# A change to a kernel

A Trainium2 kernel in raw Bass. Each change is traced through the code before it is run; then its result is given, and at the end why.

## The inputs

From the reference program:

~~~python
kernel_name = 'mk_adaln_ffn_d2_seqx_r4_a8d78d'
~~~

The reference program's inputs, by name, type and shape:

~~~text
x: float32 [8, 512, 256]
itok_B_0_3: int32 [8]
itok_B_0_8: int32 [8]
L0_cond_lora_A: float32 [4, 16, 256]
L0_cond_lora_B: float32 [4, 256, 16]
L0_cond_lang_embed: float32 [4, 256]
L0_ffn_clip_x: float32 [1]
L0_ffn_clip_down: float32 [1]
L0_ffn_w_gate: float32 [704, 256]
L0_ffn_w_up: float32 [704, 256]
L0_ffn_w_down: float32 [256, 704]
L1_cond_W1: float32 [10, 256, 64]
L1_cond_b1: float32 [10, 64]
L1_cond_W2: float32 [10, 64, 256]
L1_cond_b2: float32 [10, 256]
L1_cond_gamma: float32 [10, 256]
L1_cond_beta: float32 [10, 256]
L1_ffn_Wr: float32 [256, 9]
L1_ffn_Wg: float32 [9, 256, 704]
L1_ffn_Wu: float32 [9, 256, 704]
L1_ffn_Wd: float32 [9, 704, 256]
~~~

## The kernel

This version passes the check below. Parts that the changes do not touch are left out, as marked.

~~~python
from contextlib import ExitStack
import concourse.bass as bass
from concourse import mybir
P = 128
T = 4096
H = 256
I = 704
NB = 8
E = 9
REG = T + P
TILES = T * 2 // P + E - 1
DUMMY = E * REG
ROWS = DUMMY + P
PAY = 260
EW = 4 * I + 6 * H
MAGIC = 12582912.0
ALU = mybir.AluOpType
ACT = mybir.ActivationFunctionType
F32 = mybir.dt.float32
BF16 = mybir.dt.bfloat16
I32 = mybir.dt.int32
F16 = mybir.dt.float16
AX = mybir.AxisListType.X
AXY = mybir.AxisListType.XY
RMAX = bass.bass_isa.ReduceOp.max
CW = [P] * 5 + [I - 5 * P]
PW = [2 * I, 2 * I, 6 * H]
EXPO = 0x7F800000
SLOT = 6 * H
class Queues:
    def __init__(self, nc, ctx):
        self.nc, self.ctx = nc, ctx
        self.lists = {k: [] for k in ("pe", "act", "dve", "pool", "sp")}
        self.sems, self.count = {}, {}
        self.seen = {k: {} for k in self.lists}
    def wait(self, eng, marks):
        for name, value in marks:
            if self.seen[eng].get(name, 0) < value:
                self.seen[eng][name] = value
                s = self.sems[name]
                self.lists[eng].append(lambda e, s=s, v=value: e.wait_ge(s, v))
    def put(self, eng, name, waits, build, by=1):
        self.wait(eng, [w for w in waits if w is not None])
        if name is None:
            self.lists[eng].append(build)
            return None
        if name not in self.sems:
            self.sems[name] = self.ctx.enter_context(self.nc.semaphore("s_" + name))
            self.count[name] = 0
        self.count[name] += by
        s = self.sems[name]
        self.lists[eng].append(lambda e: build(e).then_inc(s, by))
        return (name, self.count[name])
    def dma(self, eng, name, waits, build):
        return self.put(eng, name, waits, build, 16)
def build_program(nc, x, xT, id0, id1, loraA, loraB, emb, clips, wg, wu, wd, W1, b1, W2, b2, gam, bet,
                  Wr, Wg, Wu, Wd, out):
    ctx = ExitStack()
    with ctx:
        q = Queues(nc, ctx)
        put, dma = q.put, q.dma
        Ws = nc.dram_tensor("halves", (E, P, EW), F32, kind="Internal").ap()
        Xs = nc.dram_tensor("rows", (ROWS, PAY), F32, kind="Internal").ap()
        big = ctx.enter_context(nc.sbuf_tensor("big", [P, E * EW], F32))
        small = ctx.enter_context(nc.sbuf_tensor("small", [P, 14000], F32))
        ps = ctx.enter_context(nc.psum_tensor("ps", [P, 8, 512], F32))
        psf = ps[:, :, :].rearrange("p a b -> p (a b)")
        bigf = big[:, :]
        bigh = bigf.bitcast(F16)
        def carve(base, at, shape, dt=F32):
            n = 1
            for s in shape:
                n *= s
            words = n if dt not in (BF16, F16) else (n + 1) // 2
            v = base[:, at[0]:at[0] + words]
            at[0] += words
            if dt != F32:
                v = v.bitcast(dt)
            if dt in (BF16, F16):
                v = v[:, 0:n]
            if len(shape) == 2:
                v = v.rearrange("p (a b) -> p a b", a=shape[0])
            if len(shape) == 3:
                v = v.rearrange("p (a b c) -> p a b c", a=shape[0], b=shape[1])
            return v
# ... lines 86 to 92 left out
        RB = carve(small, a, [E])
# ... lines 94 to 107 left out
        cs = carve(small, a, [2, 6])
        mx = carve(small, a, [NB])
        hmx = carve(small, a, [NB])
        SD = carve(small, a, [H])
        wdT = carve(small, a, [6, H], BF16)
# ... lines 113 to 117 left out
        wsc = carve(small, a, [27])
        common = a[0]
        a = [common]
        xin = carve(small, a, [2, 2, 512])
        AT = carve(small, a, [NB, 32])
        BT = carve(small, a, [NB, H])
        embS = carve(small, a, [NB, 2])
        tT = carve(small, a, [2, 512])
        xq = carve(small, a, [2, 1024], BF16)
        wgT = carve(small, a, [2, 6 * P], BF16)
        wuT = carve(small, a, [2, 6 * P], BF16)
        sgb = carve(small, a, [4, 512])
        ub = carve(small, a, [2, 512])
        dg = carve(small, a, [P])
        assert a[0] <= 14000, a
        a = [common]
        W1S = carve(small, a, [3, P])
        b1S = carve(small, a, [3, 1])
        W2S = carve(small, a, [3, H])
        gS = carve(small, a, [3, H])
        bS = carve(small, a, [3, H])
        a7 = [7 * EW]
        hq = carve(big, a7, [2, 6, 256], BF16)
        x1 = carve(big, a7, [3, 512])
        x1T = carve(big, a7, [2, 512])
        assert a7[0] <= 8 * EW
        xk = carve(small, a, [2, 512])
        hT1 = carve(small, a, [2, 256])
        yb = carve(small, a, [2, 512])
        st6 = carve(small, a, [2, 2, 6])
        mv = carve(small, a, [2, 2, 2])
        vpe = carve(small, a, [2, 2])
        rstd = carve(small, a, [2, 2])
        pay = [carve(small, a, [4, PAY]) for _ in range(3)]
        lnT = carve(small, a, [2, 512])
        R = [carve(small, a, [4, E]) for _ in range(9)]
        RC = [carve(small, a, [4]) for _ in range(12)]
        OH = carve(small, a, [2, 36], BF16)
        posI = [carve(small, a, [2, 4], I32) for _ in range(3)]
        assert a[0] <= 14000, a
        a = [common]
        GE = carve(small, a, [TILES, E])
        GA = carve(small, a, [TILES, E])
        tt9 = [carve(small, a, [E]) for _ in range(6)]
        t72 = [carve(small, a, [TILES]) for _ in range(3)]
        baseI = carve(small, a, [E], I32)
        U = [carve(small, a, [TILES]) for _ in range(3)]
        tables = a[0]
        xs = [carve(small, a, [PAY]) for _ in range(9)]
        xh = [carve(small, a, [2, H], F16) for _ in range(3)]
        xsT = [carve(small, a, [4, P], F16) for _ in range(2)]
        sgE = [carve(small, a, [I]) for _ in range(2)]
        hid = [carve(small, a, [I]) for _ in range(2)]
        hh = [carve(small, a, [2 * I], F16) for _ in range(2)]
        ag = [common]
        hTE = [carve(small, ag, [11, P], F16), carve(small, a, [11, P], F16)]
        yw = [carve(small, a, [H]) for _ in range(3)]
        wt = [carve(small, a, [4]) for _ in range(4)]
        xc = [carve(small, a, [5]) for _ in range(6)]
        hc = [carve(small, a, [4]) for _ in range(4)]
        identh = carve(small, a, [P], F16)
        assert a[0] <= 14000, a
        hB = bigf[:, 0:8 * 3072].rearrange("p (b c n) -> p b c n", b=8, c=6)
        cT = bigf[:, 8 * 3072:8 * 3072 + 8192].rearrange("p (b c) -> p b c", b=8)
        stage = bigf[:, 8 * EW:8 * EW + 4352]
        stg = stage[:, 0:1536].rearrange("p (c n) -> p c n", c=6)
        stu = stage[:, 1536:3072].rearrange("p (c n) -> p c n", c=6)
        std = bigf[:, 32768:32768 + 1408].rearrange("p (c n) -> p c n", c=2)
        qg = stage[:, 3072:3072 + 768].bitcast(BF16).rearrange("p (c n) -> p c n", c=6)
        qd = stage[:, 0:704].bitcast(BF16).rearrange("p (c n) -> p c n", c=2)
        k0 = put("pool", "const", [], lambda e: e.memset(ident, 0.0))
        put("pool", "const", [], lambda e: e.memset(tri, 0.0))
        put("pool", "const", [], lambda e: e.memset(onesb, 1.0))
        put("pool", "const", [], lambda e: e.memset(onesf, 1.0))
        put("pool", "const", [], lambda e: e.memset(mhalf, -0.5))
        k0 = put("pool", "const", [], lambda e: e.memset(padT, 0.0))
        put("pool", "const", [k0], lambda e: e.affine_select(out=ident, in_=ident, compare_op=ALU.not_equal,
            fill=1.0, base=0, pattern=[[-1, P]], channel_multiplier=1))
        put("pool", "const", [], lambda e: e.affine_select(out=tri, in_=tri, compare_op=ALU.is_ge,
            fill=1.0, base=0, pattern=[[-1, P]], channel_multiplier=1))
        put("pool", "const", [], lambda e: e.iota(D4, [[0, 4], [-1, E]], base=E, channel_multiplier=0,
            allow_small_or_imprecise_dtypes=True))
        put("pool", "const", [], lambda e: e.iota(RB, [[REG, E]], base=0, channel_multiplier=0,
            allow_small_or_imprecise_dtypes=True))
        put("pool", "const", [], lambda e: e.iota(base, [[REG, E]], base=0, channel_multiplier=0,
            allow_small_or_imprecise_dtypes=True))
        put("pool", "const", [], lambda e: e.iota(io72, [[1, TILES]], base=0, channel_multiplier=0,
            allow_small_or_imprecise_dtypes=True))
        put("pool", "const", [], lambda e: e.iota(pcol, [[0, 1]], base=0, channel_multiplier=1,
            allow_small_or_imprecise_dtypes=True))
        k0 = put("pool", "const", [k0], lambda e: e.iota(padT[:, 259:260].bitcast(I32), [[0, 1]], base=T,
                 channel_multiplier=1))
        kid = put("pool", "const", [k0], lambda e: e.tensor_copy(identb, ident))
        for z in (wgT, wuT):
            kz = put("dve", "edge", [], lambda e, z=z: e.memset(z[:, :, I:6 * P], 0.0))
# ... lines 213 to 215 left out
        EARLY = 12
        hl, stored = {}, {}
        def slot_in(n):
            o = n * SLOT if n < EARLY else 8 * 3072 + ((n - EARLY) % 3) * SLOT
            return bigf[:, o:o + PW[pieces[n][1]]]
        def col(v, n):
            c = 3 * pieces[n][0] + pieces[n][1]
            return v[:, c:c + 1]
        def halves_out(n):
            e_, j = pieces[n]
            w = PW[j] // 2
            if n < EARLY:
                o = (EARLY + n % 4) * SLOT
                hi, lo = bigf[:, o:o + w], bigf[:, o + w:o + 2 * w]
            else:
                o = e_ * EW + j * I
                hi, lo = bigf[:, o:o + w], bigf[:, o + EW // 2:o + EW // 2 + w]
            return hi.bitcast(F16), lo.bitcast(F16)
        def half_load(n, waits):
            e_, j = pieces[n]
            v, nm = slot_in(n), f"hl{n % 6}"
            waits = [*waits, hl.get(("hi", n - 6)), hl.get(("lo", n - 6))]
            if j < 2:
                hl["in", n] = dma("sp", nm, waits, lambda e: e.dma_start(v, (Wg, Wu)[j][e_]))
            else:
                v3 = v.rearrange("p (c n) -> p c n", c=6)
                dma("sp", nm, waits, lambda e: e.dma_start(v3[:, 0:5, :], Wd[e_, 0:640].rearrange("(c p) n -> p c n", p=P)))
                for r in range(2):
                    hl["in", n] = dma("sp", nm, [], lambda e, r=r: e.dma_start(v3[64 * r:64 * r + 64, 5, :], Wd[e_, 640:704]))
        def half_sum(n, waits):
            v = slot_in(n)
            w = PW[pieces[n][1]]
            o = 7 * EW - 768
            junk = halves_out(n)[0] if n < EARLY else bigf[:, o:o + w // 2].bitcast(F16)
            m = put("act", "hsum", [hl["in", n], stored.get(n - 4) if n < EARLY else hl["sum", n - 1], *waits], lambda e: e.activation(
                junk, v, ACT.Abs, accum_out=col(wsum, n)))
            hl["sum", n] = m
            m = put("pool", "htop", [m], lambda e: e.partition_all_reduce(col(wtop, n), col(wsum, n), P, RMAX))
            hl["top", n] = m
        def pow2(name, waits, top, un, scl):
            m = put("dve", name, waits, lambda e: e.tensor_scalar(un.bitcast(I32), top.bitcast(I32), EXPO, None, ALU.bitwise_and))
            m = put("dve", name, [m], lambda e: e.tensor_scalar(un, un, 2.0 ** -100, 2.0 ** -14, ALU.max, ALU.mult))
            return put("dve", name, [m], lambda e: e.reciprocal(scl, un))
        def half_scale(n):
            hl["sc", n] = pow2("hsc", [hl["top", n]], col(wtop, n), col(wun, n), col(wsc, n))
        def half_hi(n, waits=()):
            hl["hi", n] = put("act", "hhi", [hl["sc", n], *waits], lambda e: e.activation(
                halves_out(n)[0], slot_in(n), ACT.Copy, scale=col(wsc, n)))
        def half_lo(n):
            e_, j = pieces[n]
            w = PW[j]
            hi, lo = halves_out(n)
            hl["lo", n] = m = put("dve", "hlo", [hl["hi", n]], lambda e: e.scalar_tensor_tensor(
                lo, slot_in(n), col(wsc, n), hi, ALU.mult, ALU.subtract))
            if j == 2:
                hl["lo", n] = m = put("dve", "hlo", [m], lambda e: e.tensor_copy(lo[64:128, 5 * H:6 * H], hi[64:128, 5 * H:6 * H]))
# ... lines 272 to 279 left out
        def load_w(name, dst, src):
            dma("sp", name, [], lambda e: e.dma_start(dst[:, 0:5, :], src[0:640].rearrange("(c p) h -> p c h", p=P)))
            return dma("sp", name, [], lambda e: e.dma_start(dst[0:64, 5, :], src[640:704]))
        lg = load_w("wg", stg, wg)
# ... lines 284 to 287 left out
        def load_x(b, waits):
            lx.append(dma("sp", f"xin{b % 2}", waits, lambda e: e.dma_start(
                xin[:, b % 2], xT[:, :, 512 * b:512 * b + 512].rearrange("c p n -> p c n"))))
# ... lines 291 to 298 left out
        for b in range(NB):
            def three(e, b=b):
                v = e.value_load(ids[0:1, b:b + 1], min_val=0, max_val=3)
                s = q.sems["lora"]
                e.dma_start(AT[:, b:b + 1, :], loraA[bass.ds(v, 1)].rearrange("a p k -> p a k")).then_inc(s, 16)
                e.dma_start(BT[0:16, b:b + 1, :], loraB[bass.ds(v, 1)].rearrange("a r d -> r a d")).then_inc(s, 16)
                return e.dma_start(embS[:, b:b + 1, :], emb[bass.ds(v, 1)].rearrange("a p k -> p a k"))
            if "lora" not in q.sems:
                q.sems["lora"] = ctx.enter_context(nc.semaphore("s_lora"))
# ... lines 308 to 314 left out
        lwr = dma("sp", "wr", [], lambda e: e.dma_start(WrS, Wr))
        lpad = dma("sp", "pad", [k0], lambda e: e.dma_start(out[T:T + P, :], padT[:, 0:H]))
        lpad = dma("sp", "pad", [k0], lambda e: e.dma_start(Xs[DUMMY:DUMMY + P, :], padT))
        def quant_w(j, st, n, qb, landed, free):
            m = put("dve", "wq", [landed, kedge], lambda e: e.tensor_reduce(swg[:, j, 0:n], st, AX, ALU.max,
                                                                            apply_absolute_value=True))
            m = put("dve", "wq", [m], lambda e: e.tensor_scalar(swg[:, j, 0:n], swg[:, j, 0:n], 1.0 / 127.0,
                                                                None, ALU.mult))
            m = put("dve", "wq", [m], lambda e: e.reciprocal(rwg[:, j, 0:n], swg[:, j, 0:n]))
            for c in range(n):
                k = put("dve", "wq", [m], lambda e, c=c: e.tensor_scalar(st[:, c, :], st[:, c, :], rwg[:, j, c:c + 1],
                                                                         MAGIC, ALU.mult, ALU.add))
            k = put("dve", "wq", [k], lambda e: e.tensor_scalar(st, st, MAGIC + 127.0, MAGIC - 128.0, ALU.min, ALU.max))
            return put("dve", "wq", [k, free], lambda e: e.tensor_scalar(qb, st, MAGIC, None, ALU.subtract))
# ... lines 329 to 366 left out
        for i in range(NB + 2):
# ... lines 368 to 392 left out
            if 1 <= i <= NB:
# ... lines 394 to 403 left out
                kmx = put("dve", "mx", [cdone[b]], lambda e, b=b: e.tensor_reduce(
                    mx[:, b:b + 1], cT[:, b, :], AX, ALU.max, apply_absolute_value=True))
        def scale(col, parts, mark, n):
            m = put("dve", "sc", [mark], lambda e: e.tensor_reduce(sc[:, col:col + 1], parts, AX, ALU.max))
            m = put("pool", "par", [m], lambda e: e.partition_all_reduce(sc[:, col + 1:col + 2], sc[:, col:col + 1], P, RMAX))
            m = put("dve", "sc", [m, ksig], lambda e: e.tensor_scalar(sc[:, col:col + 1], sc[:, col + 1:col + 2],
                                                                    sig[:, n:n + 1], 1.0 / 127.0, ALU.mult, ALU.mult))
            return put("dve", "sc", [m], lambda e: e.reciprocal(sc[:, col + 1:col + 2], sc[:, col:col + 1]))
# ... lines 412 to 415 left out
        S = 16
        first_done = [pc[NB - 1], tdone[NB - 1], cdone[NB - 1]]
        tk = {}
        def mk(kind, s):
            return tk[kind, s] if s >= 0 else None
        def load_l1(b):
            def params(e):
                v = e.value_load(ids[0:1, 8 + b:9 + b], min_val=0, max_val=9)
                r, s_ = b % 3, q.sems[f"par{b % 3}"]
                e.dma_start(W1S[:, r:r + 1, :], W1[bass.ds(v, 1)].rearrange("a p k -> p a k")).then_inc(s_, 16)
                e.dma_start(b1S[0:64, r:r + 1, :], b1[bass.ds(v, 1)].rearrange("a p k -> p a k")).then_inc(s_, 16)
                e.dma_start(W2S[0:64, r:r + 1, :], W2[bass.ds(v, 1)].rearrange("a p k -> p a k")).then_inc(s_, 16)
                e.dma_start(W2S[64:65, r, :], b2[bass.ds(v, 1)]).then_inc(s_, 16)
                e.dma_start(gS[:, r, :], gam[bass.ds(v, 1)].partition_broadcast(P)).then_inc(s_, 16)
                return e.dma_start(bS[:, r, :], bet[bass.ds(v, 1)].partition_broadcast(P))
            name = f"par{b % 3}"
            if name not in q.sems:
                q.sems[name] = ctx.enter_context(nc.semaphore("s_" + name))
                q.count[name] = 0
            q.count[name] += 80
            tk["par", b] = dma("sp", name, [*(first_done if b < 3 else []), mk("beta", 2 * b - 5)], params)
        def load_xk(s):
            tk["xk", s] = dma("sp", f"xk{s % 2}", [*(first_done if s < 2 else []), mk("x1", s - 2)], lambda e: e.dma_start(
                xk[:, s % 2, :].rearrange("p (t n) -> p t n", t=2),
                x[256 * s:256 * s + 256, :].rearrange("(t p) n -> p t n", p=P)))
# ... lines 441 to 447 left out
        def quant_x(b):
            m = put("act", "xm", [kx, cdone[b]], lambda e: e.activation(cT[:, b, :], cT[:, b, :], ACT.Copy, bias=MAGIC,
                                                                       scale=sc[:, 1:2]))
            m = put("dve", "xq", [m, gu_use.get(b - 2)], lambda e: e.tensor_scalar(
                xq[:, b % 2, :], cT[:, b, :], MAGIC + 127.0, MAGIC, ALU.min, ALU.subtract))
            xqd[b] = put("dve", "xq", [m], lambda e: e.tensor_scalar(xq[:, b % 2, :], xq[:, b % 2, :], -128.0, None,
                                                                     ALU.max))
        quant_x(0)
        n = 0
        for b in range(NB):
            for c in range(6):
                w, s = P, n % 4
                first = [kz, *halved, cdone[NB - 1], ev, ksd, tdone[NB - 1], xqd[b]]
                for j, wT in enumerate((wgT, wuT)):
                    for k in range(2):
                        m = put("pe", "gu", [*first, (sil if j == 0 else freeu).get(n - 4)],
                                lambda e, j=j, k=k, wT=wT, w=w, s=s, b=b, c=c: e.matmul(
                                    ps[0:w, 4 * j + s, :], wT[:, k, P * c:P * c + w],
                                    xq[:, b % 2, 512 * k:512 * k + 512], start=(k == 0), stop=(k == 1)))
                gu_use[b] = m
                sil[n] = put("act", "sil", [m, kcs, prod.get(n - 4)], lambda e, w=w, s=s, c=c: e.activation(
                    sgb[0:w, s, :], ps[0:w, s, :], ACT.Silu, scale=cs[0:w, 0, c:c + 1]))
                if c in (0, 2, 4):
                    freeu[n] = k = put("act", "ub", [m, kcs, prod.get(n - 4)], lambda e, s=s, c=c, n_=n // 2: e.activation(
                        ub[:, n_ % 2, :], ps[:, 4 + s, :], ACT.Copy, scale=cs[:, 1, c:c + 1]))
                    prod[n] = put("pool", "prodp", [k, sil[n]], lambda e, s=s, c=c, b=b, n_=n // 2: e.tensor_tensor(
                        hB[:, b, c, :], ub[:, n_ % 2, :], sgb[:, s, :], ALU.mult))
                    pooled = prod[n]
# ... lines 476 to 478 left out
                n += 1
                if c == 1 and b + 1 < NB:
                    quant_x(b + 1)
            khm = put("dve", "hmx", [prod[n - 1], pooled], lambda e, b=b: e.tensor_reduce(hmx[:, b:b + 1], hB[:, b], AXY, ALU.max,
                                                                                 apply_absolute_value=True))
        kh = scale(2, hmx, khm, 1)
        ksd = put("dve", "dg", [kh, ksd], lambda e: e.tensor_scalar(SD, SD, sc[:, 2:3], None, ALU.mult))
        l0 = [kh, gu_use[NB - 1], sil[n - 1]]
        wload = []
        def load_expert(e_, a, z, waits):
            at_ = pieces.index((e_, 0))
            wload.append(dma("sp", f"ew{len(wload)}", [*waits, *(stored[at_ + j] for j in range(3))],
                             lambda e: e.dma_start(bigf[:, e_ * EW + a:e_ * EW + z], Ws[e_][:, a:z])))
        def zone_free(n):
            e_, j = pieces[n]
            return None if e_ == 8 else mk("hq", 2 * ((e_ * EW + EW // 2 + j * I + PW[j] // 2 - 1) // 3072) + 1)
        def st_hy(s):
            v = hB[:, s // 2, :, 256 * (s % 2):256 * (s % 2) + 256]
            tk["hy", s] = put("act", "hy", [kh], lambda e: e.activation(v, v, ACT.Copy, bias=MAGIC, scale=sc[:, 3:4]))
        def st_hq(s):
            v = hB[:, s // 2, :, 256 * (s % 2):256 * (s % 2) + 256]
            m = put("dve", "hq", [mk("hy", s), mk("pd", s - 2), *l0], lambda e: e.tensor_scalar(
                hq[:, s % 2], v, MAGIC + 127.0, MAGIC, ALU.min, ALU.subtract))
            tk["hq", s] = put("dve", "hq", [m], lambda e: e.tensor_scalar(
                hq[:, s % 2], hq[:, s % 2], -128.0, None, ALU.max))
        def st_down(s):
            for t in range(2):
                for c in range(6):
                    w = CW[c]
                    tk["pd", s] = put("pe", "pd", [*l0, mk("hq", s), mk("x1", s - 2)], lambda e, t=t, c=c, w=w: e.matmul(
                        ps[:, s % 2, 256 * t:256 * t + 256], hq[0:w, s % 2, c, P * t:P * t + P], wdT[0:w, c, :],
                        start=(c == 0), stop=(c == 5)))
        def st_x1(s):
            v = x1[:, s % 3, :]
            m = put("dve", "x1", [mk("pd", s), ksd, mk("y", s - 3), mk("xst", s - 3)], lambda e: e.tensor_tensor(
                v.rearrange("p (t n) -> p t n", t=2), ps[:, s % 2, :].rearrange("p (t n) -> p t n", t=2),
                SD.rearrange("p (a n) -> p a n", a=1).to_broadcast([P, 2, H]), ALU.mult))
            tk["x1", s] = put("dve", "x1", [m, mk("xk", s)], lambda e: e.tensor_tensor(v, v, xk[:, s % 2, :], ALU.add))
        def st_xst(s):
            v = x1[:, s % 3, :]
            tk["xst", s] = dma("sp", f"xst{s % 3}", [tk["x1", s]], lambda e: e.dma_start(
                out[256 * s:256 * s + 256, :].rearrange("(t p) n -> p t n", p=P), v.rearrange("p (t n) -> p t n", t=2)))
        def st_px(s):
            for t in range(2):
                for k in range(2):
                    m = put("pe", "px", [tk["x1", s], mk("x1T", s - 1)], lambda e, t=t, k=k: e.transpose(
                        ps[:, 2, 256 * k + P * t:256 * k + P * t + P], x1[:, s % 3, 256 * t + P * k:256 * t + P * k + P], ident))
            tk["px", s] = m
        def st_x1T(s):
            tk["x1T", s] = put("act", "x1T", [mk("px", s), mk("hd", s - 2)], lambda e: e.activation(x1T[:, s % 2, :], ps[:, 2, :], ACT.Copy))
        def st_hd(s):
            b = s // 2
            for k in range(2):
                tk["hd", s] = put("pe", "hd", [mk("x1T", s), mk("par", b), mk("relu", s - 1)], lambda e, k=k: e.matmul(
                    ps[0:64, 3, 0:256], W1S[:, b % 3, 64 * k:64 * k + 64], x1T[:, s % 2, 256 * k:256 * k + 256],
                    start=(k == 0), stop=(k == 1)))
        def st_relu(s):
            b = s // 2
            tk["relu", s] = put("act", "relu", [tk["hd", s], mk("par", b), mk("ad", s - 2)], lambda e: e.activation(
                hT1[0:64, s % 2, :], ps[0:64, 3, 0:256], ACT.Relu, bias=b1S[0:64, b % 3, :]))
        def st_ad(s):
            b = s // 2
            for t in range(2):
                tk["ad", s] = put("pe", "ad", [tk["relu", s], kone, mk("par", b), mk("y", s - 1)], lambda e, t=t: e.matmul(
                    ps[:, 4, 256 * t:256 * t + 256], hT1[0:65, s % 2, P * t:P * t + P], W2S[0:65, b % 3, :],
                    start=True, stop=True))
        def st_ln(s):
            r = s % 2
            tk["y", s] = put("dve", "y", [tk["ad", s], mk("gam", s - 2)], lambda e: e.tensor_tensor(
                yb[:, r, :], ps[:, 4, :], x1[:, s % 3, :], ALU.add))
            for t in range(2):
                m = put("dve", "bn", [tk["y", s]], lambda e, t=t: e.bn_stats(st6[:, r, t, :], yb[:, r, 256 * t:256 * t + 256]))
            for t in range(2):
                m2 = put("dve", "bn", [m], lambda e, t=t: e.bn_aggr(mv[:, r, t, :], st6[:, r, t, :]))
            m = put("dve", "bn", [m2, mk("rstd", s - 2)], lambda e: e.tensor_scalar(vpe[:, r, :], mv[:, r, :, 1], 1e-5, None, ALU.add))
            tk["rstd", s] = put("pool", "rstd", [m, mk("nrm", s - 2)], lambda e: e.tensor_tensor(
                rstd[:, r, :], vpe[:, r, :], mhalf, ALU.pow))
        def st_nrm(s):
            r = s % 2
            for t in range(2):
                tk["nrm", s] = put("dve", "nrm", [mk("rstd", s)], lambda e, t=t: e.tensor_scalar(
                    yb[:, r, 256 * t:256 * t + 256], yb[:, r, 256 * t:256 * t + 256], mv[:, r, t, 0:1], rstd[:, r, t:t + 1],
                    ALU.subtract, ALU.mult))
        def st_aff(s):
            b, r = s // 2, s % 2
            pv = pay[b % 3][:, 2 * r:2 * r + 2, :]
            y3 = yb[:, r, :].rearrange("p (t n) -> p t n", t=2)
            g3 = gS[:, b % 3:b % 3 + 1, :].to_broadcast([P, 2, H])
            b3 = bS[:, b % 3:b % 3 + 1, :].to_broadcast([P, 2, H])
            tk["gam", s] = m = put("pool", "gam", [tk["nrm", s], mk("par", b), mk("sc", b - 3)], lambda e: e.tensor_tensor(
                pv[:, :, 0:H], y3, g3, ALU.mult))
            put("pool", "gam", [], lambda e: e.iota(pv[:, :, 259:260].bitcast(I32), [[P, 2], [0, 1]], base=256 * s,
                                                    channel_multiplier=1))
            tk["beta", s] = put("pool", "gam", [m], lambda e: e.tensor_tensor(pv[:, :, 0:H], pv[:, :, 0:H], b3, ALU.add))
        def st_pl(s):
            b, r = s // 2, s % 2
            pv = pay[b % 3][:, 2 * r:2 * r + 2, :]
            for t in range(2):
                for k in range(2):
                    m = put("pe", "pl", [tk["beta", s], mk("lnT", s - 1)], lambda e, t=t, k=k: e.transpose(
                        ps[:, 5, 256 * k + P * t:256 * k + P * t + P], pv[:, t, P * k:P * k + P], ident))
            tk["pl", s] = m
        def st_lnT(s):
            tk["lnT", s] = put("act", "lnT", [mk("pl", s), mk("lg", s - 2)], lambda e: e.activation(lnT[:, s % 2, :], ps[:, 5, :], ACT.Copy))
        def st_logit(s):
            b, r = s // 2, s % 2
            for t in range(2):
                o = 16 * (2 * r + t)
                for k in range(2):
                    tk["lg", s] = put("pe", "lg", [tk["lnT", s], lwr, mk("L", b - 1)], lambda e, t=t, k=k, o=o: e.matmul(
                        ps[:, 6, o:o + E], lnT[:, r, 256 * k + P * t:256 * k + P * t + P], WrS[:, k, :],
                        start=(k == 0), stop=(k == 1)))
        def bc(v):
            return v.rearrange("p (t a) -> p t a", a=1).to_broadcast([P, 4, E])
        def tt(name, waits, o, i0, i1, op):
            return put("dve", name, waits, lambda e: e.tensor_tensor(o, i0, i1, op))
        def red(name, waits, o, i0, op):
            return put("dve", name, waits, lambda e: e.tensor_reduce(o, i0, AX, op))
        def st_route(b):
            Lg, Eq, oh1, L2, oh2, dl, ex, pr, pos = R[0:9]
            m1, k1, m2, k2, Z, rz, p1, p2, ws, rws = RC[0:10]
            lv = ps[:, 6, 0:64].rearrange("p (t n) -> p t n", t=4)[:, :, 0:E]
            m = tk["L", b] = put("dve", "rt", [tk["lg", 2 * b + 1], mk("route", b - 1), mk("ex", b - 1)], lambda e: e.tensor_copy(Lg, lv))
            m = red("rt", [m], m1, Lg, ALU.max)
            mm = m
            m = tt("rt", [m], Eq, Lg, bc(m1), ALU.is_equal)
            md = tt("rt", [mm], dl, Lg, bc(m1), ALU.subtract)
            mex = tk["ex", b] = put("act", "ex", [md], lambda e: e.activation(ex, dl, ACT.Exp))
            m = tt("rt", [m], Eq, Eq, D4, ALU.mult)
            m = red("rt", [m], k1, Eq, ALU.max)
            mo1 = tt("rt", [m], oh1, D4, bc(k1), ALU.is_equal)
            m = put("dve", "rt", [mo1], lambda e: e.scalar_tensor_tensor(L2, oh1, -3.0e38, Lg, ALU.mult, ALU.add))
            m = red("rt", [m], m2, L2, ALU.max)
            m = tt("rt", [m], Eq, L2, bc(m2), ALU.is_equal)
            m = tt("rt", [m], Eq, Eq, D4, ALU.mult)
            m = red("rt", [m], k2, Eq, ALU.max)
            mo2 = tt("rt", [m], oh2, D4, bc(k2), ALU.is_equal)
            o3 = OH[:, b % 2, :].rearrange("p (t n) -> p t n", t=4)
            m = tt("rt", [mo2, mk("rk", b - 2)], o3, oh1, oh2, ALU.add)
            tk["oh", b] = m
            tk["mex", b] = mex
        def st_rank(b):
            put("pe", "rk", [tk["oh", b], mk("pos", b - 1)], lambda e: e.matmul(ps[:, 7, 0:36], tri, OH[:, b % 2, :], start=True, stop=True))
            tk["rk", b] = put("pe", "rk", [], lambda e: e.matmul(ps[:, 7, 64:100], onesb, OH[:, b % 2, :], start=True, stop=True))
        def st_route2(b):
            Lg, Eq, oh1, L2, oh2, dl, ex, pr, pos = R[0:9]
            m1, k1, m2, k2, Z, rz, p1, p2, ws, rws = RC[0:10]
            mex = tk["mex", b]
            m = red("rt", [mex], Z, ex, ALU.add)
            m = put("dve", "rt", [m], lambda e: e.reciprocal(rz, Z))
            m = tt("rt", [m], pr, ex, bc(rz), ALU.mult)
            ma = tt("rt", [m], Eq, pr, oh1, ALU.mult)
            mb = tt("rt", [m], dl, pr, oh2, ALU.mult)
            ma = red("rt", [ma], p1, Eq, ALU.add)
            mb = red("rt", [mb], p2, dl, ALU.add)
            m = tt("rt", [mb], ws, p1, p2, ALU.add)
            m = put("dve", "rt", [m], lambda e: e.reciprocal(rws, ws))
            pv = pay[b % 3]
            tt("rt", [m, mk("sc", b - 3)], pv[:, :, 256], p1, rws, ALU.mult)
            m = tt("rt", [], pv[:, :, 257], p2, rws, ALU.mult)
            for t in range(4):
                m = tt("rt", [tk["rk", b], m, k0], pos[:, t, :], ps[:, 7, 9 * t:9 * t + 9], base, ALU.add)
                m = tt("rt", [m], base, ps[:, 7, 64 + 9 * t:73 + 9 * t], base, ALU.add)
            tk["pos", b] = m
            ma = tt("rt", [m], Eq, pos, oh1, ALU.mult)
            mb = tt("rt", [m], dl, pos, oh2, ALU.mult)
            ma = red("rt", [ma], pv[:, :, 258], Eq, ALU.add)
            mb = red("rt", [mb], RC[10], dl, ALU.add)
            put("dve", "rt", [ma, mk("sc", b - 3)], lambda e: e.tensor_copy(posI[b % 3][:, 0, :], pv[:, :, 258]))
            tk["route", b] = put("dve", "rt", [mb], lambda e: e.tensor_copy(posI[b % 3][:, 1, :], RC[10]))
        def st_scatter(b, half):
            for t in range(2 * half, 2 * half + 2):
                for k in range(2):
                    tk["sc", b] = dma("pool", f"sc{b % 3}", [tk["route", b], tk["beta", 2 * b + 1]], lambda e, t=t, k=k:
                        e.indirect_dma_start(out=Xs[:, :], out_offset=bass.IndirectOffsetOnAxis(
                            ap=posI[b % 3][:, k, t:t + 1], axis=0), in_=pay[b % 3][:, t, :], in_offset=None))
        for i in range(S + 11):
            def at(lag, f):
                if 0 <= i - lag < S:
                    f(i - lag)
            def piece(lag, f, *more):
                if 0 <= i - lag < 27 - EARLY:
                    f(EARLY + i - lag, *more)
            rb, odd = divmod(i - 8, 2)
            at(1, st_hq)
            at(2, st_x1)
            at(5, st_nrm)
            at(4, st_ln)
            piece(3, half_lo)
            piece(2, half_scale)
            if 0 <= rb < NB:
                (st_route2 if odd else st_route)(rb)
            at(5, st_aff)
            sb, half = divmod(i - 9, 2)
            if 0 <= sb < NB:
                st_scatter(sb, half)
            at(3, st_hd)
            at(6, st_pl)
            at(1, st_down)
            at(2, st_px)
            at(3, st_relu)
            at(6, st_lnT)
            at(0, st_hy)
            at(2, st_x1T)
            piece(1, half_sum, [])
            if 0 <= i - 2 < 27 - EARLY:
                half_hi(EARLY + i - 2, [zone_free(EARLY + i - 2)])
            at(3, st_ad)
            at(6, st_logit)
            if not odd and 0 <= rb < NB:
                st_rank(rb)
            if 2 <= i < S:
                load_xk(i)
            at(2, st_xst)
            piece(0, half_load, [hl.get(("hi", EARLY + i - 3)), hl.get(("lo", EARLY + i - 3)), *l0, ev, xqd[NB - 1]])
            if i == S - 1:
                load_expert(4, 0, 4096, [mk("hq", 13)])
            if i == S + 1:
                load_expert(4, 4096, EW, [mk("hq", S - 1)])
            if i == S + 2:
                load_expert(5, 0, EW, [mk("hq", S - 1), hl["lo", 26]])
            if i == S + 4:
                load_expert(6, 0, EW, [hl["lo", 26]])
            if i == S + 5:
                load_expert(7, 0, EW, [tk["y", S - 1], tk["xst", S - 1], tk["pd", S - 1], tk["x1", S - 1]])
            b = (i - 5) // 2 + 3
            if i >= 6 and i % 2 == 0 and 3 <= b < NB:
                load_l1(b)
        last = NB - 1
        cond_done = [tk["route", last], tk["lg", S - 1], tk["rk", last], tk["ex", last], tk["lnT", S - 1],
                     tk["beta", S - 1], tk["ad", S - 1]]
        cnt, nt, cum, A9, one9, tmp = tt9
        e72, r72, _ = t72
        m = tt("tb", cond_done, cnt, base, RB, ALU.subtract)
        mI = put("dve", "tb", [], lambda e: e.tensor_copy(baseI, base))
        m1_ = put("dve", "tb", [], lambda e: e.memset(one9, 1.0))
        m = put("dve", "tb", [m], lambda e: e.tensor_scalar(tmp, cnt, 1.0 / 128, 127.0 / 256, ALU.mult, ALU.add))
        m = put("dve", "tb", [m], lambda e: e.tensor_scalar(nt, tmp, MAGIC, MAGIC, ALU.add, ALU.subtract))
        ma = put("dve", "tb", [m], lambda e: e.tensor_scalar(A9, nt, -128.0, float(REG), ALU.mult, ALU.add))
        m = put("dve", "tb", [m, m1_], lambda e: e.tensor_tensor_scan(cum, one9, nt, 0.0, ALU.mult, ALU.add))
        c72 = cum.rearrange("p (a n) -> p a n", a=1).to_broadcast([P, TILES, E])
        a72 = A9.rearrange("p (a n) -> p a n", a=1).to_broadcast([P, TILES, E])
        i72 = io72.rearrange("p (t a) -> p t a", a=1).to_broadcast([P, TILES, E])
        m = tt("tb", [m], GE, i72, c72, ALU.is_ge)
        mr = tt("tb", [m], GA, GE, a72, ALU.mult)
        me = red("tb", [m], e72, GE, ALU.add)
        mr = red("tb", [mr], r72, GA, ALU.add)
        me = put("dve", "tb", [me], lambda e: e.tensor_scalar(e72, e72, float(E - 1), float(2 * EW), ALU.min, ALU.mult))
        me = put("dve", "tb", [me], lambda e: e.tensor_copy(offI, e72))
        mr = put("dve", "tb", [mr], lambda e: e.scalar_tensor_tensor(r72, io72, 128.0, r72, ALU.mult, ALU.add))
        mr = put("dve", "tb", [mr], lambda e: e.tensor_scalar(rowF, r72, float(DUMMY), None, ALU.min))
        ms = put("dve", "tb", [mr], lambda e: e.tensor_scalar(slotF, rowF, pcol, None, ALU.add))
        tab = put("dve", "tb", [mr], lambda e: e.tensor_copy(rowI, rowF))
        for e_ in range(E):
            def padded(e, e_=e_):
                v = e.value_load(baseI[0:1, e_:e_ + 1], min_val=0, max_val=DUMMY - P)
                return e.dma_start(Xs[bass.ds(v, P), :], padT)
            lpad = dma("sp", "pad", [mI], padded)
        mg = me
        put("dve", "tu", [me], lambda e: e.tensor_scalar(GA[:, :, 0:1], GE[:, :, 0:1], -1.0, 1.0, ALU.mult, ALU.add))
        mg = tt("tu", [], GA[:, :, 1:E], GE[:, :, 0:E - 1], GE[:, :, 1:E], ALU.subtract)
        mg = put("dve", "tu", [mg], lambda e: e.tensor_copy(GA[:, :, E - 1], GE[:, :, E - 2]))
        w3 = wun.rearrange("p (n j) -> p j n", j=3)
# ... lines 742 to 747 left out
        def load_rows(t):
            def rows(e):
                v = e.value_load(rowI[0:1, t:t + 1], min_val=0, max_val=DUMMY)
                return e.dma_start(xs[t % 9], Xs[bass.ds(v, P), :])
            tk["xs", t] = dma("sp", f"xs{t % 9}", [tab, *rows_ready, mk("add", t - 9)], rows)
        def x_bound(t):
            tk["xa", t] = put("act", "xa", [mk("xs", t), mk("xp", t - 3), mk("xc", t - 6)], lambda e: e.activation(
                xh[t % 3][:, 0, :], xs[t % 9][:, 0:H], ACT.Abs, accum_out=xc[t % 6][:, 0:1]))
        def x_scale(t):
            c = xc[t % 6]
            tk["xsc", t] = pow2("xsc", [mk("xa", t), mk("sg", t - 6), mk("hid", t - 6)], c[:, 0:1], c[:, 1:2], c[:, 2:3])
            put("dve", "xc", [tk["xsc", t], mg], lambda e: e.tensor_scalar(c[:, 3:4], c[:, 1:2], U[0][:, t:t + 1], None, ALU.mult))
            tk["xc", t] = put("dve", "xc", [], lambda e: e.tensor_scalar(c[:, 4:5], c[:, 1:2], U[1][:, t:t + 1], None, ALU.mult))
        def x_hi(t):
            tk["xhi", t] = put("act", "xhi", [mk("xsc", t)], lambda e: e.activation(
                xh[t % 3][:, 0, :], xs[t % 9][:, 0:H], ACT.Copy, scale=xc[t % 6][:, 2:3]))
        def x_lo(t):
            tk["xlo", t] = put("dve", "xlo", [mk("xhi", t), mk("xp", t - 3)], lambda e: e.scalar_tensor_tensor(
                xh[t % 3][:, 1, :], xs[t % 9][:, 0:H], xc[t % 6][:, 2:3], xh[t % 3][:, 0, :], ALU.mult, ALU.subtract))
        psx = ps[:, 6, :].bitcast(F16)
        psh = psf[:, 2048:3072].bitcast(F16)
        def turn_rows(t):
            for k in range(4):
                tk["xp", t] = put("pe", "xp", [mk("xlo", t), mk("xhi", t), kidh, mk("xsT", t - 1)], lambda e, k=k: e.transpose(
                    psx[:, P * k:P * k + P], xh[t % 3][:, k // 2, P * (k % 2):P * (k % 2) + P], identh))
        def evac_rows(t):
            tk["xsT", t] = put("dve", "xsT", [mk("xp", t), mk("up", t - 2)], lambda e: e.tensor_copy(
                xsT[t % 2], psx[:, 0:4 * P].rearrange("p (k n) -> p k n", k=4)))
        off = {}
        def proj(t, j, free):
            def first(e):
                off[t] = e.value_load(offI[0:1, t:t + 1], min_val=0, max_val=(E - 1) * 2 * EW)
            if j == 0:
                put("pe", None, [tab], first)
            for h in range(2):
                for n, (k, xp, wp) in enumerate([(k, *c) for k in range(2) for c in ((0, 0), (0, 1), (1, 0))]):
                    m = put("pe", ("gate", "up")[j], [tk["xsT", t], free, *wload, hl["hi", 26], hl["lo", 26]], lambda e, h=h, k=k, xp=xp, wp=wp, n=n: e.matmul(
                        ps[:, 2 * j + h, 0:352], xsT[t % 2][:, 2 * xp + k, :],
                        bigh[:, bass.ds(off[t] + wp * EW + (2 * j + k) * I + 352 * h, 352)], start=(n == 0), stop=(n == 5)))
            tk[("gate", "up")[j], t] = m
        def silu(t):
            tk["sg", t] = put("act", "sg", [tk["gate", t], mk("xc", t), mk("hid", t - 2)], lambda e: e.activation(
                sgE[t % 2].rearrange("p (a n) -> p a n", a=2), ps[:, 0:2, 0:352], ACT.Silu, scale=xc[t % 6][:, 3:4]))
        def times(t):
            tk["hid", t] = put("dve", "hid", [mk("sg", t), mk("up", t), mk("hhi", t - 2), mk("hlo", t - 2)],
                               lambda e: e.scalar_tensor_tensor(
                hid[t % 2].rearrange("p (a n) -> p a n", a=2), ps[:, 2:4, 0:352], xc[t % 6][:, 4:5],
                sgE[t % 2].rearrange("p (a n) -> p a n", a=2), ALU.mult, ALU.mult))
        def h_bound(t):
            tk["ha", t] = put("act", "ha", [mk("hid", t), mk("hp", t - 2), mk("yw", t - 4)], lambda e: e.activation(
                hh[t % 2][:, 0:I], hid[t % 2], ACT.Abs, accum_out=hc[t % 4][:, 0:1]))
        def h_scale(t):
            c = hc[t % 4]
            tk["hsc2", t] = pow2("hsc2", [mk("ha", t), mk("yw", t - 4)], c[:, 0:1], c[:, 1:2], c[:, 2:3])
        def h_hi(t):
            tk["hhi", t] = put("act", "hhi2", [mk("hsc2", t)], lambda e: e.activation(
                hh[t % 2][:, 0:I], hid[t % 2], ACT.Copy, scale=hc[t % 4][:, 2:3]))
        def h_lo(t):
            for o, a_, b_ in ((I, 5 * P, I), (6 * P, 0, 5 * P)):
                tk["hlo", t] = put("dve", "hlo2", [mk("hhi", t), mk("hp", t - 2)], lambda e, o=o, a_=a_, b_=b_: e.scalar_tensor_tensor(
                    hh[t % 2][:, o:o + b_ - a_], hid[t % 2][:, a_:b_], hc[t % 4][:, 2:3], hh[t % 2][:, a_:b_],
                    ALU.mult, ALU.subtract))
        def turn_hid(t):
            for c in range(11):
                tk["hp", t] = put("pe", "hp", [mk("hhi", t), mk("hlo", t), mk("hTa", t - 1), mk("hTb", t - 1)], lambda e, c=c: e.transpose(
                    psh[:, P * c:P * c + P], hh[t % 2][:, P * c:P * c + P], identh))
        def evac_hid_a(t):
            tk["hTa", t] = put("act", "hTa", [mk("hp", t), mk("dn", t - 2), mg], lambda e: e.activation(
                hTE[t % 2][:, 0:8, :], psh[:, 0:1024].rearrange("p (c n) -> p c n", c=8), ACT.Copy))
        def evac_hid_b(t):
            tk["hTb", t] = put("dve", "hTb", [mk("hp", t), mk("dn", t - 2), mg], lambda e: e.tensor_copy(
                hTE[t % 2][:, 8:11, :], psh[:, 1024:1408].rearrange("p (c n) -> p c n", c=3)))
        def down(t):
            terms = [(P, 5, 1, 5)] + [(P, *x) for c in range(5) for x in ((c, 0, c), (c, 1, c), (6 + c, 0, c))] + [(64, 5, 0, 5)]
            for n, (w, hc_, wp, c) in enumerate(terms):
                tk["dn", t] = put("pe", "dn", [mk("hTa", t), mk("hTb", t), mk("yw", t - 1)], lambda e, n=n, w=w, hc_=hc_, wp=wp, c=c: e.matmul(
                    ps[:, 7, 0:H], hTE[t % 2][0:w, hc_, :], bigh[0:w, bass.ds(off[t] + wp * EW + 4 * I + H * c, H)],
                    start=(n == 0), stop=(n == len(terms) - 1)))
        def weigh(t):
            x_, w_ = xs[t % 9], wt[t % 4]
            put("dve", "w", [tk["xs", t], mk("yw", t - 4), ms], lambda e: e.scalar_tensor_tensor(
                w_[:, 0:1], x_[:, 258:259], slotF[:, t:t + 1], x_[:, 256:257], ALU.is_equal, ALU.mult))
            m = put("dve", "w", [], lambda e: e.scalar_tensor_tensor(
                w_[:, 1:2], x_[:, 258:259], slotF[:, t:t + 1], x_[:, 257:258], ALU.not_equal, ALU.mult))
            tk["w", t] = put("dve", "w", [m, mk("hsc2", t)], lambda e: e.tensor_scalar(
                w_[:, 2:3], w_[:, 0:1], w_[:, 1:2], hc[t % 4][:, 1:2], ALU.add, ALU.mult))
        def finish(t):
            tk["yw", t] = put("dve", "yw", [mk("w", t), tk["dn", t], mk("add", t - 3)], lambda e: e.tensor_scalar(
                yw[t % 3], ps[:, 7, 0:H], wt[t % 4][:, 2:3], U[2][:, t:t + 1], ALU.mult, ALU.mult))
            tk["add", t] = dma("pool", "add", [tk["yw", t], mk("add", t - 1), *out_ready], lambda e: e.indirect_dma_start(
                out=out[:, :], out_offset=bass.IndirectOffsetOnAxis(ap=xs[t % 9][:, 259:260].bitcast(I32), axis=0),
                in_=yw[t % 3], in_offset=None, compute_op=ALU.add))
# ... lines 840 to 850 left out
            def on(lag, f):
                if 0 <= t - lag < TILES:
                    f(t - lag)
# ... lines 854 to 877 left out
        def _(e):
            for f in q.lists["sp"]:
                f(e)
        @block.tensor
        def _(e):
            for f in q.lists["pe"]:
                f(e)
        @block.scalar
        def _(e):
            for f in q.lists["act"]:
                f(e)
        @block.vector
        def _(e):
            for f in q.lists["dve"]:
                f(e)
        @block.gpsimd
        def _(e):
            for f in q.lists["pool"]:
                f(e)
def kernel(x, itok_B_0_3, itok_B_0_8, L0_cond_lora_A, L0_cond_lora_B, L0_cond_lang_embed, L0_ffn_clip_x,
# ... lines 898 to 903 left out
    def split(a, k):
        a = np.asarray(a)
        lead, n = a.shape[:-2], a.shape[-1]
        a = a.reshape(*lead, k, 128, n)
        return np.ascontiguousarray(np.swapaxes(a, -3, -2)).reshape(*lead, 128, k * n)
# ... lines 909 to 935 left out
    for name, a in ins.items():
        a = np.ascontiguousarray(a)
        arrays["in_" + name] = a
        aps[name] = nc.dram_tensor("in_" + name, a.shape, mb.dt.from_np(a.dtype), kind="ExternalInput").ap()
    out = nc.dram_tensor("out_0", (4096 + 128, 256), mb.dt.float32, kind="ExternalOutput").ap()
# ... lines 941 to 945 left out
~~~

## The check

Each version is built for the chip and then run in the instruction-level simulator with its race detector on. The run must end, and the outputs must be finite and agree with the reference within bounds. A version can fail by a data race, a semaphore race, a deadlock, NaN or inf, wrong values, a read of memory that it has not written, or a refusal by the build. The simulator fills memory that was never written with NaN and refuses most reads of bytes that still belong to an earlier tile.

## Change 1, to the kernel above

~~~diff
--- before.py
+++ after.py
@@ -148,6 +148,8 @@
         mv = carve(small, a, [2, 2, 2])
         vpe = carve(small, a, [2, 2])
         rstd = carve(small, a, [2, 2])
+        nm = carve(small, a, [2, 2])
+        nb = carve(small, a, [2, 2])
         pay = [carve(small, a, [4, PAY]) for _ in range(3)]
         lnT = carve(small, a, [2, 512])
         R = [carve(small, a, [4, E]) for _ in range(9)]
@@ -550,15 +552,18 @@
                 m = put("dve", "bn", [tk["y", s]], lambda e, t=t: e.bn_stats(st6[:, r, t, :], yb[:, r, 256 * t:256 * t + 256]))
             for t in range(2):
                 m2 = put("dve", "bn", [m], lambda e, t=t: e.bn_aggr(mv[:, r, t, :], st6[:, r, t, :]))
-            m = put("dve", "bn", [m2, mk("rstd", s - 2)], lambda e: e.tensor_scalar(vpe[:, r, :], mv[:, r, :, 1], 1e-5, None, ALU.add))
-            tk["rstd", s] = put("pool", "rstd", [m, mk("nrm", s - 2)], lambda e: e.tensor_tensor(
+            put("dve", "bn", [m2, mk("rstd", s - 2)], lambda e: e.tensor_scalar(nm[:, r, :], mv[:, r, :, 0], -1.0, None, ALU.mult))
+            m = put("dve", "bn", [], lambda e: e.tensor_scalar(vpe[:, r, :], mv[:, r, :, 1], 1e-5, None, ALU.add))
+            m = put("pool", "rstd", [m, mk("nrm", s - 2)], lambda e: e.tensor_tensor(
                 rstd[:, r, :], vpe[:, r, :], mhalf, ALU.pow))
+            tk["rstd", s] = put("pool", "rstd", [m], lambda e: e.tensor_tensor(
+                nb[:, r, :], nm[:, r, :], rstd[:, r, :], ALU.mult))
         def st_nrm(s):
             r = s % 2
             for t in range(2):
-                tk["nrm", s] = put("dve", "nrm", [mk("rstd", s)], lambda e, t=t: e.tensor_scalar(
-                    yb[:, r, 256 * t:256 * t + 256], yb[:, r, 256 * t:256 * t + 256], mv[:, r, t, 0:1], rstd[:, r, t:t + 1],
-                    ALU.subtract, ALU.mult))
+                tk["nrm", s] = put("act", "nrm", [mk("rstd", s)], lambda e, t=t: e.activation(
+                    yb[:, r, 256 * t:256 * t + 256], yb[:, r, 256 * t:256 * t + 256], ACT.Identity,
+                    bias=nb[:, r, t:t + 1], scale=rstd[:, r, t:t + 1]))
         def st_aff(s):
             b, r = s // 2, s % 2
             pv = pay[b % 3][:, 2 * r:2 * r + 2, :]
@@ -594,11 +599,14 @@
             return put("dve", name, waits, lambda e: e.tensor_tensor(o, i0, i1, op))
         def red(name, waits, o, i0, op):
             return put("dve", name, waits, lambda e: e.tensor_reduce(o, i0, AX, op))
+        def st_L(b):
+            lv = ps[:, 6, 0:64].rearrange("p (t n) -> p t n", t=4)[:, :, 0:E]
+            tk["L", b] = put("dve", "rt", [tk["lg", 2 * b + 1], mk("route", b - 1), mk("ex", b - 1)], lambda e:
+                             e.tensor_copy(R[0], lv))
         def st_route(b):
             Lg, Eq, oh1, L2, oh2, dl, ex, pr, pos = R[0:9]
             m1, k1, m2, k2, Z, rz, p1, p2, ws, rws = RC[0:10]
-            lv = ps[:, 6, 0:64].rearrange("p (t n) -> p t n", t=4)[:, :, 0:E]
-            m = tk["L", b] = put("dve", "rt", [tk["lg", 2 * b + 1], mk("route", b - 1), mk("ex", b - 1)], lambda e: e.tensor_copy(Lg, lv))
+            m = tk["L", b]
             m = red("rt", [m], m1, Lg, ALU.max)
             mm = m
             m = tt("rt", [m], Eq, Lg, bc(m1), ALU.is_equal)
@@ -652,57 +660,59 @@
                     tk["sc", b] = dma("pool", f"sc{b % 3}", [tk["route", b], tk["beta", 2 * b + 1]], lambda e, t=t, k=k:
                         e.indirect_dma_start(out=Xs[:, :], out_offset=bass.IndirectOffsetOnAxis(
                             ap=posI[b % 3][:, k, t:t + 1], axis=0), in_=pay[b % 3][:, t, :], in_offset=None))
-        for i in range(S + 11):
+        for i in range(S + 9):
             def at(lag, f):
                 if 0 <= i - lag < S:
                     f(i - lag)
             def piece(lag, f, *more):
                 if 0 <= i - lag < 27 - EARLY:
                     f(EARLY + i - lag, *more)
-            rb, odd = divmod(i - 8, 2)
+            rb, odd = divmod(i - 6, 2)
+            sb, half = divmod(i - 7, 2)
+            at(4, st_aff)
             at(1, st_hq)
             at(2, st_x1)
-            at(5, st_nrm)
-            at(4, st_ln)
+            if not odd and 0 <= rb < NB:
+                st_L(rb)
+            at(3, st_ln)
+            piece(1, half_sum, [])
+            at(1, st_down)
+            at(2, st_px)
+            at(2, st_x1T)
+            at(4, st_pl)
+            at(2, st_hd)
+            at(2, st_relu)
+            at(4, st_lnT)
+            at(0, st_hy)
             piece(3, half_lo)
             piece(2, half_scale)
+            at(3, st_nrm)
+            if 0 <= i - 2 < 27 - EARLY:
+                half_hi(EARLY + i - 2, [zone_free(EARLY + i - 2)])
+            at(4, st_logit)
+            at(2, st_ad)
             if 0 <= rb < NB:
                 (st_route2 if odd else st_route)(rb)
-            at(5, st_aff)
-            sb, half = divmod(i - 9, 2)
+                if not odd:
+                    st_rank(rb)
             if 0 <= sb < NB:
                 st_scatter(sb, half)
-            at(3, st_hd)
-            at(6, st_pl)
-            at(1, st_down)
-            at(2, st_px)
-            at(3, st_relu)
-            at(6, st_lnT)
-            at(0, st_hy)
-            at(2, st_x1T)
-            piece(1, half_sum, [])
-            if 0 <= i - 2 < 27 - EARLY:
-                half_hi(EARLY + i - 2, [zone_free(EARLY + i - 2)])
-            at(3, st_ad)
-            at(6, st_logit)
-            if not odd and 0 <= rb < NB:
-                st_rank(rb)
             if 2 <= i < S:
                 load_xk(i)
             at(2, st_xst)
             piece(0, half_load, [hl.get(("hi", EARLY + i - 3)), hl.get(("lo", EARLY + i - 3)), *l0, ev, xqd[NB - 1]])
             if i == S - 1:
                 load_expert(4, 0, 4096, [mk("hq", 13)])
+            if i == S:
+                load_expert(4, 4096, EW, [mk("hq", S - 1)])
             if i == S + 1:
-                load_expert(4, 4096, EW, [mk("hq", S - 1)])
+                load_expert(5, 0, EW, [mk("hq", S - 1), hl["lo", 26]])
             if i == S + 2:
-                load_expert(5, 0, EW, [mk("hq", S - 1), hl["lo", 26]])
-            if i == S + 4:
                 load_expert(6, 0, EW, [hl["lo", 26]])
-            if i == S + 5:
+            if i == S + 3:
                 load_expert(7, 0, EW, [tk["y", S - 1], tk["xst", S - 1], tk["pd", S - 1], tk["x1", S - 1]])
             b = (i - 5) // 2 + 3
-            if i >= 6 and i % 2 == 0 and 3 <= b < NB:
+            if i >= 5 and i % 2 == 1 and 3 <= b < NB:
                 load_l1(b)
         last = NB - 1
         cond_done = [tk["route", last], tk["lg", S - 1], tk["rk", last], tk["ex", last], tk["lnT", S - 1],
~~~

### Trace

1. Hunks in order.
 - Carve: `nm`, `nb`, [2, 2] fp32 each, placed before `pay`, shifting `pay`, `lnT`, `R`, `RC`, `OH`, `posI` by 8 words.
 - `st_ln`: a DVE op for `nm`, a Pool op for `nb`; `tk["rstd", s]` now marks the `nb` write.
 - `st_nrm`: moves from DVE to ScalarE, in place on `yb`, semaphore `nrm`.
 - `st_L`: the copy from PSUM bank 6 to `R[0]` leaves `st_route`.
 - Loop: 25 trips, lags shortened (ln 3, nrm 3, aff 4, pl/lnT/logit 4, hd/relu/ad 2, route from i=6, scatter from i=7), body reordered, expert loads and `load_l1` earlier.

2. Space. Phase two after `common`: parameters 384+3+768+768+768 = 2691 words; xk, hT1, yb 2560; st6, mv, vpe, rstd 40; new 8; pay 3120; lnT 1024; R, RC, OH, posI 324+48+36+24 = 432. Total 9875. Phase one needs 2048+256+2048+16+1024+1024+768+768+2048+1024+128 = 11152 under the same assert, so phase two fits.

3. Does the 8-word shift create an unordered alias? `pay` is now common+5299..8419, over first-phase `tT`, `xq`, `wgT`, `wuT`, `sgb`. Its first writers follow `nrm`, hence `hq`, whose waits hold `*l0` (`kh`, last `gu`, last `sil`). Phase three's DVE tables wait for `cond_done`, which holds `tk["beta", S - 1]`; that follows ScalarE's last read of `nb` and `rstd`. Row loads also take `rows_ready`, whose lines are left out; its content is not assumed.

4. Can a wait point at a missing mark? `mk` indexes `tk` directly, so a late put would be a KeyError. Trip i=5: `st_aff(1)` needs nrm(1), put at i=4; `st_x1(3)` needs pd(3) from i=4, y(0) from i=3, xst(0) from i=2; `st_ln(2)` needs ad(2) from i=4 and gam(0) from i=4. Then px(3), x1T(3), hd(3), relu(3) follow one another, and `st_ad(3)` needs y(2), placed above it. `st_pl(1)` follows `st_aff(1)`. All present.

5. Trip i=6: `st_L(0)` needs lg(1), put at i=5. `st_logit(2)` needs `mk("L", 0)`, put earlier in the same body; this is the reason for the split. In general logit(2b) is at i=2b+4 and L(b-1) also at 2b+4, ahead of it. `st_route(0)` then `st_rank(0)` puts `rk` after `oh`; route2(0) at i=7 finds rk(0). For b=1, `mk("pos", 0)` exists from i=7. Last: L and route(7) at i=20, route2(7) at 21, scatters at 21 and 22, within 25 trips.

6. Deadlock? Every printed wait takes a mark returned by an earlier put, and each engine list is filled in that same order, so the new order adds no circular wait.

7. New DVE pair. `nm` waits `[m2, mk("rstd", s - 2)]`. The second `put` for `vpe` has `[]`, but the same queue already waited for m2, so both bn_aggr writes landed. Both ops only read `mv`; no hazard lies between them. `vpe` reuse: the previous reader is pow(s-2), below mark rstd(s-2) on the Pool semaphore. `nm` reuse: nb(s-2) is exactly that mark. `mv` reuse: bn_aggr(s+2) waits a later `bn` count, which covers both readers.

8. Pool pair. pow waits m, the later `bn` count, which covers `nm` as well, and nrm(s-2), which covers ScalarE's reads of `rstd` and `nb`. `nb` waits pow's own mark: a Pool-to-Pool dependency explicitly waited. All operands are SBUF, [P, 2].

9. ScalarE normalisation. `Identity` gives scale*x+bias = rstd*x - mean*rstd, equal to the old subtract-multiply apart from rounding. The Trainium skill, in "ScalarE: Activation LUTs", allows scale and bias as per-partition pointer operands. Is `yb` written before? The rstd(s) mark follows `bn`, which follows y(s). The next writer y(s+2) waits gam(s), which waits nrm(s). `st_nrm` leaves both halves under one increasing ScalarE count, and the second mark is kept.

10. Does moving nrm remove a DVE order something relied on? `mv` was covered in step 7. `vpe` waits rstd(s-2), and pow carries nrm(s-2) itself. `gam` waits the mark rather than an engine. Closed.

11. PSUM banks: 2 is px waiting x1T(s-1); 3 is hd waiting relu(s-1); 4 is ad waiting y(s-1); 5 is pl waiting lnT(s-1); 6 is lg waiting L(b-1), and L(b) waiting lg(2b+1); 7 is rk waiting pos(b-1). The shorter lags leave each bank fenced in both directions. The three-deep `x1` slot waits y(s-3) and xst(s-3); y follows ad, relu, hd, x1T, px, so all readers of the slot finished.

12. Route scratch. L(b) overwrites `R[0]` after route(b-1), the last `rt` count of that block, and after ex(b-1). `st_route` takes `m = tk["L", b]`, so `red` waits the copy. The late `md` overwrite of `dl` sits behind the same DVE queue waits. `ex` is rewritten after md, which follows route(b-1), so Z of b-1 was read.

13. `pay[b % 3]`: aff(2b) at i=2b+4 takes sc(b-3); its last scatter was put at i=2b+2, so the mark is the full count, not half. route2(b) at 2b+7 likewise. Scatter(b) waits beta(2b+1), a count above both iotas, put at i=2b+5.

14. Parameters: `load_l1` runs at i=5,7,9,11,13 for b=3..7, wanting beta(2b-5), put at i=2b-1, the same trip, earlier. First use is hd(2b) at i=2b+2. beta(2b-5) follows every reader of the old slot, W1S through bS. The sum of increments per call is unchanged.

15. Weight pieces: half_lo keeps lag 3, half_scale and half_hi lag 2, half_sum lag 1; sum precedes the scaling of its predecessor. `zone_free` marks come from `st_hq`, still above. half_load at the end finds lo(EARLY+i-3) from the same trip.

16. Expert loads. Expert 4 head is 17408..21504, hB block 6, hq(13). Its tail waits hq(15), put at i=16, the load's trip. Expert 5 at i=17 wants lo(26), put at i=17 above it. Expert 6 at i=18 covers the slots to 29184 and junk at 29696, all before lo(26). Expert 7 at i=19 wants y(15) from i=18 and xst(15) from i=17; y(15) follows hd(15), the last reader of `x1T`.

17. Numerics: could rounding flip a top-two choice? The change is of fp32 last-place size, comparable with the previous form, so a flip needs a near tie. A small residual risk.

18. Weighing: no unfenced access or missing mark was found. The riskiest new access is the ScalarE in-place rewrite of `yb` reading `nb`; it is closed by `[mk("rstd", s)]` on the `nb` mark and by `[m, mk("nrm", s - 2)]` on Pool. The forecast is a pass, with the remaining doubt in rounding and the omitted lines.

Verdict before the run: it passes the check (chance of passing: 88 in 100).

### Result

The version passed the check.

## Why change 1 passed

A near version failed with a data race:

~~~text
PsumBankConflict: PSUM bank conflict (core 0): PE WRITE(ps) and the earlier DVE READ(ps) both use PSUM bank 6, partitions 0-31, and nothing orders them: the earlier instruction is DVE instruction #233 and engine PE is only synchronized with DVE instructions through #221.
Prior Instruction I-22413 : DVE TensorCopy wait:S[s_lg]>=8 out=[dt.float32@small_set+11818:[[14000, 128], [1, 36]]] in=[dt.float32@ps_set+3072:[[4096, 128], [16, 4], [1, 9]]]  update:S[s_rt]++1
[cut]
~~~

From that version to this one:

~~~diff
--- before.py
+++ after.py
@@ -589,7 +589,7 @@
             b, r = s // 2, s % 2
             for t in range(2):
-                o = 64 * (b % 2) + 16 * (2 * r + t)
+                o = 16 * (2 * r + t)
                 for k in range(2):
-                    tk["lg", s] = put("pe", "lg", [tk["lnT", s], lwr, mk("L", b - 2)], lambda e, t=t, k=k, o=o: e.matmul(
+                    tk["lg", s] = put("pe", "lg", [tk["lnT", s], lwr, mk("L", b - 1)], lambda e, t=t, k=k, o=o: e.matmul(
                         ps[:, 6, o:o + E], lnT[:, r, 256 * k + P * t:256 * k + P * t + P], WrS[:, k, :],
                         start=(k == 0), stop=(k == 1)))
@@ -600,9 +600,12 @@
         def red(name, waits, o, i0, op):
             return put("dve", name, waits, lambda e: e.tensor_reduce(o, i0, AX, op))
+        def st_L(b):
+            lv = ps[:, 6, 0:64].rearrange("p (t n) -> p t n", t=4)[:, :, 0:E]
+            tk["L", b] = put("dve", "rt", [tk["lg", 2 * b + 1], mk("route", b - 1), mk("ex", b - 1)], lambda e:
+                             e.tensor_copy(R[0], lv))
         def st_route(b):
             Lg, Eq, oh1, L2, oh2, dl, ex, pr, pos = R[0:9]
             m1, k1, m2, k2, Z, rz, p1, p2, ws, rws = RC[0:10]
-            lv = ps[:, 6, 64 * (b % 2):64 * (b % 2) + 64].rearrange("p (t n) -> p t n", t=4)[:, :, 0:E]
-            m = tk["L", b] = put("dve", "rt", [tk["lg", 2 * b + 1], mk("route", b - 1), mk("ex", b - 1)], lambda e: e.tensor_copy(Lg, lv))
+            m = tk["L", b]
             m = red("rt", [m], m1, Lg, ALU.max)
             mm = m
@@ -670,4 +673,6 @@
             at(1, st_hq)
             at(2, st_x1)
+            if not odd and 0 <= rb < NB:
+                st_L(rb)
             at(3, st_ln)
             piece(1, half_sum, [])
~~~

The easiest place to break was PSUM bank 6. `st_logit` writes it on PE and the `R[0]` copy reads it on DVE. With lag 4, `st_logit(2b)` falls in trip i = 2b+4, the same trip as L(b-1). The wait `mk("L", b - 1)` keeps PE behind that read. The split makes the wait possible: `st_L(rb)` stands above `at(4, st_logit)`, while the rest of `st_route` stays below it.

The near version waited only for `mk("L", b - 2)` and alternated columns with `64 * (b % 2)`, inside the same bank. Its message shows a DVE TensorCopy reading ps+3072 (6 × 512, bank 6) after `S[s_lg]>=8`. Each s adds four matmuls, so 8 is lg(1) and the copy is L(0). The unnamed PE write is likely a logit matmul of b = 1, for which L(-1) gives no wait.

The deciding rule is in the message and in the Trainium skill's "PSUM — Partial Sum Buffer": accesses by two engines to one bank × quadrant must be ordered, and disjoint columns do not help.

The trace in hindsight. The forecast was right. Step 5 decided it: logit(2b) and L(b-1) share trip 2b+4, "ahead of it", and that is "the reason for the split". Step 11 names the bank 6 fence.

Step 16 is false in "17408..21504, hB block 6". Block 6 is 18432..21504, so the load also covers 17408..18432 of block 5. `mk("hq", 13)` covers both.

Step 11 lists banks 2 to 7 and omits 0 and 1. `st_down` waits `mk("x1", s - 2)`, which fences them. The other sums and trips recount correctly.

Step 3 leaves `rows_ready` open, and step 15 relies on the partly omitted `half_lo`. The simulator pass settles the rounding doubt of step 17 for the tested inputs only. A chip run is not run.

To carry over. When pipeline lags shrink around a single PSUM bank, check that the producer waits for the previous block's read on the other engine, and that this read, if it falls in the same trip, is issued earlier in the loop body. Alternating columns within the bank does not replace that wait.
